# A change to a kernel

A Trainium2 kernel in raw Bass. Each change is traced through the code before it is run; then its result is given, and at the end why.

## The inputs

From the reference program:

~~~python
kernel_name = 'mk_xattn_seq_d1_seqx_r4_c5e457'
~~~

The reference program's inputs, by name, type and shape:

~~~text
x: float32 [4, 512, 512]
ctx_2048: float32 [4, 64, 512]
mask_Bx1xSxS2_ff0: float32 [4, 1, 512, 64]
L0_xattn_Wq: float32 [512, 512]
L0_xattn_bq: float32 [512]
L0_xattn_Wk: float32 [512, 128]
L0_xattn_bk: float32 [128]
L0_xattn_Wv: float32 [512, 128]
L0_xattn_bv: float32 [128]
L0_xattn_Wo: float32 [512, 512]
L0_xattn_bo: float32 [512]
L0_xattn_gamma: float32 [512]
L0_xattn_beta: float32 [512]
~~~

## The kernel

This version passes the check below. Parts that the changes do not touch are left out, as marked.

~~~python
from contextlib import ExitStack
import numpy as np
import concourse.bass as bass
from concourse import mybir
ALU = mybir.AluOpType
ACT = mybir.ActivationFunctionType
AX = mybir.AxisListType
F32 = mybir.dt.float32
F32R = mybir.dt.float32r
BF16 = mybir.dt.bfloat16
P = 128
B, L, S, D = 4, 512, 64, 512
NH, KVH = 32, 8
HD = D // NH
NC = D // P
HPC = NH // NC
KPC = KVH // NC
PAIRS = HPC // 2
GRP = NH // KVH
BLK = 32
NB = L // BLK
EPS = 1e-6
SCALE = 0.25
C_ID, C_HEAD = 0, P
C_HALF = C_HEAD + GRP
C_PART = C_HALF + 2
C_EARLY = C_PART + 1
C_MASK, C_SPREAD = C_EARLY, C_EARLY + P
C_MAX = C_SPREAD + NC * P
C_SUM = C_MAX + PAIRS * P
C_ALL = C_SUM + (NC + 2) * BLK
ITEMS = {
    "lead": ["Q0", "Q1", "Q2"],
    "first": ["Q3", "Q0", "Q1", "Q2", "R0", "R1", "R2", "R3"],
    "loop": ["Q3", "O0", "O1", "Q0", "Q1", "O2", "Q2", "O3", "R0", "R1", "R2", "R3"],
    "last": ["Q3", "O0", "O1", "O2", "O3", "R0", "R1", "R2", "R3"],
}
BEFORE = len(ITEMS["lead"]) + len(ITEMS["first"])
PER_LOOP = len(ITEMS["loop"])
def item(b, name, part):
    at = ITEMS[part].index(name)
    if part == "lead":
        return at
    if part == "first":
        return len(ITEMS["lead"]) + at
    return PER_LOOP * b - PER_LOOP + BEFORE + at
def bank_of(name, part):
    return item(1, name, part) % 2
def cross_attention(nc, x_t, x_n, ctx_t, mask_t, wq, bq, wk, bk, wv, bv, wo, bo, gamma, beta, consts, out):
    with ExitStack() as ctx:
        def sb(name, shape, dt=F32):
            return ctx.enter_context(nc.sbuf_tensor(name, shape, dt))
        def sem(name):
            return ctx.enter_context(nc.semaphore(name))
# ... lines 55 to 63 left out
        gamma_sb = sb("gamma_sb", [P, D])
        beta_sb = sb("beta_sb", [P, D])
# ... lines 66 to 69 left out
        xt_raw = sb("xt_raw", [P, NC, L])
# ... lines 71 to 91 left out
        o_sb = sb("o_sb", [P, NC, L])
# ... lines 93 to 95 left out
        o_hi = sb("o_hi", [P, NC, L], F32R)
        o_lo = sb("o_lo", [P, NC, L], F32R)
# ... lines 98 to 100 left out
        mean_var = sb("mean_var", [P, NC, 2])
        var_eps = sb("var_eps", [P, NC])
        rstd = sb("rstd", [P, NC])
        eps = sb("eps", [P, 1])
        neg_half = sb("neg_half", [P, 1])
        ps_s = ctx.enter_context(nc.psum_tensor("ps_s", [P, PAIRS, L], F32))
        ps_o = ctx.enter_context(nc.psum_tensor("ps_o", [P, L], F32))
        ps_z = ctx.enter_context(nc.psum_tensor("ps_z", [P, L], F32))
        ps_w = ctx.enter_context(nc.psum_tensor("ps_w", [P, 2, L], F32))
# ... lines 110 to 116 left out
        y_dma = [sem(f"y_dma{t}") for t in range(NC)]
# ... lines 118 to 121 left out
        zeroed = sem("zeroed")
# ... lines 123 to 157 left out
        item_done = sem("item_done")
        last_out_done = sem("last_out_done")
        q_read = sem("q_read")
        q_hi_done = sem("q_hi_done")
        norm_done = sem("norm_done")
        o_hi_ready = sem("o_hi_ready")
        o_lo_ready = sem("o_lo_ready")
        end_lo_ready = sem("end_lo_ready")
        res_ready = sem("res_ready")
        resid_done = sem("resid_done")
        stats_done = sem("stats_done")
        mean_done = sem("mean_done")
        gamma_done = sem("gamma_done")
        eps_done = sem("eps_done")
        rstd_done = sem("rstd_done")
        scaled = sem("scaled")
        y_ready = sem("y_ready")
# ... lines 175 to 237 left out
        def _(pe):
# ... lines 239 to 256 left out
            def spread_item(bt, c, bank, free=None, second=0):
                pe.wait_ge(rsum_ready, bt + 1 + second)
                if free:
                    pe.wait_ge(*free)
                sel = const_r[:, C_SPREAD - C_EARLY + c * P:C_SPREAD - C_EARLY + (c + 1) * P]
                mm(ps_w[:, bank, :], sel, rsum_parts[:, second, :], start=True, stop=True).then_inc(item_done, 1)
# ... lines 263 to 268 left out
            def out_item(bt, t, bank, free=None):
                if free:
                    pe.wait_ge(*free)
                pe.wait_ge(o_lo_ready, 4 * bt + 4)
                for c in range(NC):
                    last = out_products(ps_w[:, bank, :], c, t)
                last.then_inc(item_done, 1)
# ... lines 276 to 292 left out
            def shift(b, c):
                if isinstance(b, int) and b == 0 and c == 0:
                    pe.wait_ge(neg_pick_ready, 1)
                pe.wait_ge(max_ready, 4 * b + c + 1)
                for j in range(PAIRS):
                    last = mm(ps_s[:, j, :], neg_pick[:, j * P:(j + 1) * P], max_rows[:],
                              start=False, stop=True, skip_group_check=True)
                    if j % 2 == 1:
                        last.then_inc(shifted, 1)
            def outputs(b, c):
                i = 4 * b + c
                pe.wait_ge(exp_done, 2 * i + 2)
                if not (isinstance(i, int) and i == 0):
                    pe.wait_ge(o_copied, i)
                if c == 0:
                    pe.wait_ge(v_ready, b + 1)
                for j in range(PAIRS):
                    mm(ps_o[BLK * j:BLK * (j + 1), :], v_blk[:, KPC * c + j // 2, :, :], probs[:, c % 2, j, :],
                       start=True, stop=True)
# ... lines 312 to 321 left out
                              probs[:, c % 2, j, :], start=c == 0 or split and c == 3,
                              stop=c == NC - 1 or split and c == 2, skip_group_check=True)
                last.then_inc(pv_done, 1)
            def shift_with_values(b, c, before, split=False):
                last_step = (b, c - 1) if c else (b - 1, NC - 1)
                if before:
                    outputs(*last_step)
                shift(b, c)
                if not before:
                    outputs(*last_step)
                sums(*last_step, split)
            pe.wait_ge(k_in, 2 * 16)
            for k in range(NC):
                last = mm(ps_o[:, 0:B * S], wk_sb[:, k, :], ctx_sb[:, k, :], start=k == 0, stop=k == NC - 1)
            last.then_inc(kt_done, 1)
            def v_item(b):
                if b == 0:
                    pe.wait_ge(v_in, 2 * 16)
                if b == 2:
                    pe.wait_ge(v_copied, 1)
                for k in range(NC):
                    for h in range(2):
                        last = mm(ps_z[h * S:(h + 1) * S, b * P:(b + 1) * P], ctx_sb[:, k, b * S:(b + 1) * S],
                                  wv_sb[:, k, :], start=k == 0, stop=k == NC - 1)
                last.then_inc(v_done, 1)
# ... lines 347 to 365 left out
            def pair_of_steps(b, part):
                tail = part == "loop"
                if part == "lead":
                    v_item(0)
                    v_item(1)
                scores(b + 1, 0)
                q_item(b + 1, 1, bank_of("Q1", part), (resid_done, 4 * b - 2) if tail else None)
                if tail:
                    out_item(b - 1, 2, bank_of("O2", part))
                elif part == "lead":
                    v_item(2)
                if part == "lead":
                    shift(b + 1, 0)
                    v_item(3)
                else:
                    shift_with_values(b + 1, 0, before=not tail)
                scores(b + 1, 1)
                q_item(b + 1, 2, bank_of("Q2", part))
                if tail:
                    out_item(b - 1, 3, bank_of("O3", part), (resid_done, 4 * b - 1))
                if not tail:
                    outputs(b + 1, 0)
                shift(b + 1, 1)
                if tail:
                    outputs(b + 1, 0)
                if part != "lead":
                    spread_item(b, 0, bank_of("R0", part), (q_read, 4 * b + 7) if tail else None)
                sums(b + 1, 0)
                if part != "lead":
                    spread_item(b, 1, bank_of("R1", part), (resid_done, 4 * b) if tail else (q_read, 4 * b + 7))
                    spread_item(b, 2, bank_of("R2", part), (norm_done, 4 * b + 1))
                    spread_item(b, 3, bank_of("R3", part), (norm_done, 4 * b + 2))
            def iteration(b, part):
                tail = part != "first"
                scores(b, 2)
                q_item(b, 3, bank_of("Q3", part), (norm_done, 4 * b - 1) if tail else None)
                if tail:
                    out_item(b - 1, 0, bank_of("O0", part))
                shift_with_values(b, 2, before=not tail)
                scores(b, 3)
                if tail:
                    out_item(b - 1, 1, bank_of("O1", part))
                if part != "last":
                    q_item(b + 1, 0, bank_of("Q0", part), (resid_done, 4 * b - 3) if tail else None)
                else:
                    out_item(b - 1, 2, bank_of("O2", part), (resid_done, 4 * b - 3))
                shift_with_values(b, 3, before=not tail, split=part == "last")
                if part == "last":
                    out_item(b - 1, 3, bank_of("O3", part), (resid_done, 4 * b - 2))
                else:
                    pair_of_steps(b, part)
            pair_of_steps(-1, "lead")
            iteration(0, "first")
# ... lines 419 to 423 left out
            def start_tile(t):
                pe.wait_ge(res_ready, 4 * b + t + 1)
                mm(ps_s[:, t, :], const[:, C_ID:C_ID + P], xt_raw[:, t, :], start=True, stop=False, skip_group_check=True)
            pe.wait_ge(exp_done, 8 * B)
            start_tile(0)
            outputs(b, 3)
            sums(b, 3, split=True)
            spread_item(b, 0, bank_of("R0", "last"), (resid_done, 4 * b - 1))
            spread_item(b, 1, bank_of("R1", "last"), (resid_done, 4 * b))
            start_tile(1)
            spread_item(b, 2, bank_of("R2", "last"), (norm_done, 4 * b + 1))
            start_tile(2)
            start_tile(3)
            for c in range(NC):
                if c in (0, 3):
                    pe.wait_ge(end_lo_ready, 1 + c // 3)
                else:
                    pe.wait_ge(o_lo_ready, 4 * b + c)
                for t in range(NC):
                    last = out_products(ps_s[:, t, :], c, t, first=False)
                    if c == 3:
                        last.then_inc(last_out_done, 1)
                    if c == 2 and t == 0:
                        spread_item(b, 3, bank_of("R3", "last"), (norm_done, 4 * b + 2), second=1)
        @block.scalar
        def _(act):
            act.dma_start(wk_sb[:], wk.rearrange("(k p) n -> p k n", p=P)).then_inc(k_in, 16)
            for k in range(NC):
                act.dma_start(y[:, k, :], wq[k * P:(k + 1) * P, :]).then_inc(y_dma[k], 16)
            go = nc.scalar.activation
            def x_high(b, k):
# ... lines 455 to 460 left out
            def q_high(b, c, n, bank):
                act.wait_ge(item_done, n + 1)
                for h in range(2):
                    r = slice(h * 64, h * 64 + 64)
                    go(q_parts[r, c % 2, h, :], ps_w[r, bank, :], ACT.Identity,
                       bias=bq_sb[r, c:c + 1]).then_inc(q_hi_done, 1)
            def exps(b, c):
                for g in range(2):
                    act.wait_ge(shifted, 2 * (4 * b + c) + g + 1)
                    go(probs[:, c % 2, 2 * g:2 * g + 2, :], ps_s[:, 2 * g:2 * g + 2, :], ACT.Exp).then_inc(exp_done, 1)
            def copy_out(b, c, again):
                act.wait_ge(pv_done, 4 * b + c + 1)
                if again:
                    act.wait_ge(o_lo_ready, 4 * b - 4 + c + 1)
                go(o_sb[:, c, :], ps_o[:], ACT.Copy).then_inc(o_copied, 1)
            def rsum_high(b):
                act.wait_ge(z_read, b + 1)
                go(rsum_hi[:, 0, :], rsum[:, 0, :], ACT.Copy).then_inc(rsum_hi_done, 1)
            def o_high(bt, c):
                act.wait_ge(norm_done, 4 * bt + c + 1)
                go(o_hi[:, c, :], o_sb[:, c, :], ACT.Copy).then_inc(o_hi_ready, 1)
            def scale(bt, t):
                act.wait_ge(gamma_done, 4 * bt + t + 1)
                act.wait_ge(rstd_done, 4 * bt + t + 1)
                go(y[:, t, :], y[:, t, :], ACT.Copy, scale=rstd[:, t:t + 1]).then_inc(scaled, 1)
            act.wait_ge(zeroed, 4)
            go(var_eps[:, 0:1], eps[:], ACT.Exp)
            act.wait_ge(early_in, 16)
            go(pick.rearrange("p (h o d) -> p h o d", h=KVH, d=HD),
               const[:, C_ID:C_ID + P].rearrange("p (h o d) -> p h o d", h=KVH, o=1).broadcast_to([P, KVH, P // HD, HD]),
# ... lines 491 to 506 left out
            def pair_of_steps(b, part):
                tail = part == "loop"
                q_high(b + 1, 1, item(b, "Q1", part), bank_of("Q1", part))
                exps(b + 1, 0)
                if part != "lead":
                    copy_out(b, 3, again=tail)
                if tail:
                    scale(b - 1, 1)
                if part != "lead":
                    rsum_high(b)
                q_high(b + 1, 2, item(b, "Q2", part), bank_of("Q2", part))
                exps(b + 1, 1)
                if part != "lead":
                    o_high(b, 0)
                    o_high(b, 1)
                copy_out(b + 1, 0, again=part != "lead")
                if tail:
                    scale(b - 1, 2)
                if part != "lead":
                    o_high(b, 2)
                    o_high(b, 3)
                if tail:
                    scale(b - 1, 3)
            def iteration(b, part):
                tail = part != "first"
                q_high(b, 3, item(b, "Q3", part), bank_of("Q3", part))
                exps(b, 2)
                copy_out(b, 1, again=tail)
                if part != "last":
                    for k in range(NC):
                        x_high(b + 1, k)
                    act.wait_ge(scores_done, 8 * b + 8)
                    mask_round(b + 1)
                    q_high(b + 1, 0, item(b, "Q0", part), bank_of("Q0", part))
                exps(b, 3)
                copy_out(b, 2, again=tail)
                if tail:
                    scale(b - 1, 0)
                if part == "first":
                    for k in range(NC):
                        act.wait_ge(res_in[k], 16)
                        go(wo_hi[:, k, :], res_x[:, k, :], ACT.Copy).then_inc(wo_hi_ready, 1)
                if part != "last":
                    pair_of_steps(b, part)
            pair_of_steps(-1, "lead")
            iteration(0, "first")
            with act.Fori(1, B - 1) as b:
                iteration(b, "loop")
            iteration(B - 1, "last")
            copy_out(B - 1, 3, again=True)
            for c in range(3):
                o_high(B - 1, c)
            scale(B - 2, 1)
            o_high(B - 1, 3)
            scale(B - 2, 2)
            scale(B - 2, 3)
            for t in range(NC):
                scale(B - 1, t)
        @block.vector
        def _(dve):
            v = nc.vector
            def q_low(b, c, bank):
                for h in range(2):
                    r, o = slice(h * 64, h * 64 + 64), slice(64 - h * 64, 128 - h * 64)
                    dve.wait_ge(q_hi_done, 2 * (4 * b + c) + h + 1)
                    last = v.scalar_tensor_tensor(q_parts[o, c % 2, h, :], ps_w[r, bank, :], bq_sb[r, c:c + 1],
                                                  q_parts[r, c % 2, h, :].bitcast(F32), ALU.add, ALU.subtract)
                last.then_inc(q_read, 1)
# ... lines 575 to 603 left out
            def reciprocals(b, tile=None, chunks=NC, second=0):
                dve.wait_ge(pv_done, 4 * b + chunks)
                if tile:
                    dve.wait_ge(stats_done, 4 * tile[0] + tile[1] + 1)
                v.reciprocal(rsum[:, second, :], ps_z[:]).then_inc(z_read, 1)
                if tile:
                    mean_of(tile[1])
            def round_reciprocals(b, second):
                dve.wait_ge(z_read, b + 1 + second)
                v.tensor_copy(rsum_hi[:, second, :], rsum[:, second, :]).then_inc(rsum_hi_done, 1)
            def split_reciprocals(b, second=0):
                dve.wait_ge(rsum_hi_done, b + 1 + second)
                v.scalar_tensor_tensor(rsum_parts[:, second, :], rsum_hi[:, second, :].bitcast(F32),
                                       const[:, C_PART:C_PART + 1], rsum[:, second, :],
                                       ALU.mult, ALU.add).then_inc(rsum_ready, 1)
            def end_low(b, c):
                dve.wait_ge(o_hi_ready, 4 * b + c + 1)
                v.tensor_tensor(o_lo[:, c, :], o_sb[:, c, :], o_hi[:, c, :].bitcast(F32), ALU.subtract).then_inc(end_lo_ready, 1)
            def normalise(b, c, part, tile=None):
                dve.wait_ge(item_done, item(b, f"R{c}", part) + 1)
                dve.wait_ge(o_copied, 4 * b + c + 1)
                if tile:
                    dve.wait_ge(stats_done, 4 * tile[0] + tile[1] + 1)
                v.tensor_tensor(o_sb[:, c, :], ps_w[:, bank_of(f"R{c}", part), :], o_sb[:, c, :],
                                ALU.mult).then_inc(norm_done, 1)
                if tile:
                    mean_of(tile[1])
            def residual(bt, t, part, tile=None):
                dve.wait_ge(item_done, item(bt + 1, f"O{t}", part) + 1)
                dve.wait_ge(res_ready, 4 * bt + t + 1)
                dve.wait_ge(y_dma[t], 16 * (bt + 1))
                if tile:
                    dve.wait_ge(stats_done, 4 * tile[0] + tile[1] + 1)
                v.tensor_tensor(y[:, t, :], ps_w[:, bank_of(f"O{t}", part), :], res_x[:, t, :], ALU.add).then_inc(resid_done, 1)
                if tile:
                    mean_of(tile[1])
            def statistics(bt, t):
                dve.wait_ge(resid_done, 4 * bt + t + 1)
                v.bn_stats(stats[:, t, :], y[:, t, :]).then_inc(stats_done, 1)
            def mean_of(t):
                v.bn_aggr(mean_var[:, t, :], stats[:, t, :]).then_inc(mean_done, 1)
            def times_gamma(bt, t, src=y):
                dve.wait_ge(mean_done, 4 * bt + t + 1)
                if src is not y:
                    dve.wait_ge(y_dma[t], 16 * (bt + 1))
                v.scalar_tensor_tensor(y[:, t, :], src[:, t, :], mean_var[:, t, 0:1], gamma_sb[:],
                                       ALU.subtract, ALU.mult).then_inc(gamma_done, 1)
            def wq_split(k):
                dve.wait_ge(y_dma[k], 16)
                v.tensor_copy(wq_hi[:, k, :], y[:, k, :]).then_inc(wq_hi_ready, 1)
                dve.wait_ge(wq_hi_ready, k + 1)
# ... lines 655 to 660 left out
            def v_copy(half):
                dve.wait_ge(v_done, 2 * half + 2)
                b = slice(2 * half, 2 * half + 2)
                v.tensor_tensor(v_rows[:, b, :], ps_z[:].rearrange("p (b n) -> p b n", b=B)[:, b, :],
                                bv_sb[:].rearrange("p (o n) -> p o n", o=1).broadcast_to([P, 2, P]), ALU.add).then_inc(v_copied, 1)
# ... lines 666 to 681 left out
            def pair_of_steps(b, part):
                tail = part == "loop"
                if part == "lead":
                    dve.wait_ge(v_in, 2 * 16)
                    v_copy(0)
                maxima(b + 1, 0, (b - 1, 1) if tail else None)
                q_low(b + 1, 1, bank_of("Q1", part))
                if part == "lead":
                    v_copy(1)
                if tail:
                    times_gamma(b - 1, 1)
                    residual(b - 1, 2, part)
                    statistics(b - 1, 2)
                if part != "lead":
                    reciprocals(b, (b - 1, 2) if tail else None)
                maxima(b + 1, 1)
                if part != "lead":
                    split_reciprocals(b)
                q_low(b + 1, 2, bank_of("Q2", part))
                if part != "lead":
                    normalise(b, 0, part)
                if tail:
                    residual(b - 1, 3, part)
                if part != "lead":
                    normalise(b, 1, part)
                if tail:
                    statistics(b - 1, 3)
                    times_gamma(b - 1, 2)
                if part != "lead":
                    normalise(b, 2, part, (b - 1, 3) if tail else None)
                    normalise(b, 3, part)
                if tail:
                    times_gamma(b - 1, 3)
            def iteration(b, part):
                tail = part != "first"
                maxima(b, 2)
                q_low(b, 3, bank_of("Q3", part))
                if tail:
                    residual(b - 1, 0, part)
                    statistics(b - 1, 0)
                maxima(b, 3, (b - 1, 0) if tail else None)
                if part != "last":
                    mask_low(b + 1)
                if tail:
                    residual(b - 1, 1, part)
                    times_gamma(b - 1, 0)
                if part != "last":
                    q_low(b + 1, 0, bank_of("Q0", part))
                if tail:
                    statistics(b - 1, 1)
                if part != "last":
                    pair_of_steps(b, part)
            pair_of_steps(-1, "lead")
            iteration(0, "first")
            with dve.Fori(1, B - 1) as b:
                iteration(b, "loop")
            iteration(B - 1, "last")
            b = B - 1
            reciprocals(b, (b - 1, 1), chunks=3)
            round_reciprocals(b, 0)
            split_reciprocals(b, 0)
            residual(b - 1, 2, "last")
            residual(b - 1, 3, "last")
            normalise(b, 0, "last")
            normalise(b, 1, "last")
            end_low(b, 0)
            reciprocals(b, second=1)
            round_reciprocals(b, 1)
            normalise(b, 2, "last")
            split_reciprocals(b, 1)
            statistics(b - 1, 2)
            times_gamma(b - 1, 1)
            normalise(b, 3, "last", (b - 1, 2))
            statistics(b - 1, 3)
            dve.wait_ge(stats_done, 4 * b)
            end_low(b, 3)
            mean_of(3)
            times_gamma(b - 1, 2)
            times_gamma(b - 1, 3)
            for t in range(NC):
                dve.wait_ge(last_out_done, t + 1)
                if t:
                    dve.wait_ge(stats_done, 4 * b + t)
                v.bn_stats(stats[:, t, :], ps_s[:, t, :]).then_inc(stats_done, 1)
                if t:
                    mean_of(t - 1)
                    times_gamma(b, t - 1, src=ps_s)
            dve.wait_ge(stats_done, 4 * b + 4)
            mean_of(3)
            times_gamma(b, 3, src=ps_s)
            for t in (1, 2, 3):
                dve.wait_ge(scaled, 4 * b + t + 1)
                v.tensor_tensor(y[:, t, :], y[:, t, :], beta_sb[:], ALU.add).then_inc(end_y_ready, 1)
        @block.gpsimd
        def _(pool):
# ... lines 777 to 787 left out
            def v_blocks(b):
                src = v_rows[:, b, :] if isinstance(b, int) else v_rows[:, bass.ds(b, 1), :].rearrange("p o n -> p (o n)")
                half = const[:, C_HALF:C_HALF + 2].rearrange("p (o h r) -> p o h r", o=1, r=1).broadcast_to([P, KVH, 2, HD])
                gp.tensor_tensor(v_blk[:], src.rearrange("p (k o d) -> p k o d", k=KVH, o=1).broadcast_to([P, KVH, 2, HD]),
                                 half, ALU.mult).then_inc(v_ready, 1)
            def x_low(b, k):
                pool.wait_ge(x_hi_ready, 4 * b + k + 1)
                gp.tensor_tensor(x_lo[:, k, :], xt_raw[:, k, :], x_hi[:, k, :].bitcast(F32), ALU.subtract).then_inc(x_lo_ready, 1)
            def o_low(bt, c):
                pool.wait_ge(o_hi_ready, 4 * bt + c + 1)
                gp.tensor_tensor(o_lo[:, c, :], o_sb[:, c, :], o_hi[:, c, :].bitcast(F32), ALU.subtract).then_inc(o_lo_ready, 1)
            def add_bo(bt, t, place=res_x):
                if place is res_x:
                    pool.wait_ge(res_in[t], 16 * (bt + 2))
                else:
                    pool.wait_ge(last_x_in[t], 16)
                gp.tensor_tensor(place[:, t, :], place[:, t, :], bo_sb[:], ALU.add).then_inc(res_ready, 1)
            def inv_std(bt, t):
                m = 4 * bt + t + 1
                pool.wait_ge(mean_done, m)
                gp.tensor_tensor(var_eps[:, t:t + 1], mean_var[:, t, 1:2], eps[:], ALU.add).then_inc(eps_done, 1)
                pool.wait_ge(eps_done, m)
                gp.tensor_tensor(rstd[:, t:t + 1], var_eps[:, t:t + 1], neg_half[:], ALU.pow).then_inc(rstd_done, 1)
            def add_beta(bt, t):
                pool.wait_ge(scaled, 4 * bt + t + 1)
                gp.tensor_tensor(y[:, t, :], y[:, t, :], beta_sb[:], ALU.add).then_inc(y_ready, 1)
            gp.memset(max_cols[:], 0.0).then_inc(zeroed, 1)
            gp.memset(oth_max[:], 0.0).then_inc(zeroed, 1)
            gp.memset(eps[:], EPS).then_inc(zeroed, 1)
            gp.memset(neg_half[:], -0.5).then_inc(zeroed, 1)
            for k in range(NC):
                x_low(0, k)
            pool.wait_ge(early_in, 16)
            for c in range(NC):
                if c % 2 == 0:
                    pool.wait_ge(rep_copied_a, 1 + c // 2)
                    pool.wait_ge(rep_copied_d, 1 + c // 2)
                if c == 2:
                    pool.wait_ge(v_copied, 1)
                    v_blocks(0)
                k_blocks(0, c)
            pool.wait_ge(v_copied, 2)
            pool.wait_ge(zeroed, 4)
            pool.wait_ge(vec_in, 3 * 16)
            def blocks(b, c):
                pool.wait_ge(scores_done, 8 * b + 2 * c + 2)
                k_blocks(b + 1, c)
            def pair_of_steps(b, part):
                tail = part == "loop"
                blocks(b, 2)
                if tail:
                    inv_std(b - 1, 1)
                    add_beta(b - 1, 1)
                pool.wait_ge(pv_done, 4 * b + 4)
                v_blocks(b + 1)
                if tail:
                    inv_std(b - 1, 2)
                blocks(b, 3)
                o_low(b, 0)
                if tail:
                    inv_std(b - 1, 3)
                for c in range(1, NC):
                    o_low(b, c)
                if tail:
                    add_beta(b - 1, 2)
                    add_beta(b - 1, 3)
            def iteration(b, part):
                tail = part != "first"
                if tail:
                    add_bo(b - 1, 0)
                    add_bo(b - 1, 1)
                if part != "last":
                    blocks(b, 0)
                if part != "last":
                    for k in range(NC):
                        x_low(b + 1, k)
                    blocks(b, 1)
                if tail:
                    add_bo(b - 1, 2)
                    add_bo(b - 1, 3)
                    inv_std(b - 1, 0)
                if part == "last":
                    for t in range(NC):
                        add_bo(b, t, xt_raw)
                if tail:
                    add_beta(b - 1, 0)
                else:
                    for k in range(NC):
                        pool.wait_ge(wo_hi_ready, k + 1)
                        gp.tensor_tensor(wo_lo[:, k, :], res_x[:, k, :], wo_hi[:, k, :].bitcast(F32),
                                         ALU.subtract).then_inc(wo_lo_ready, 1)
                if part != "last":
                    pair_of_steps(b, part)
            iteration(0, "first")
            with pool.Fori(1, B - 1) as b:
                iteration(b, "loop")
            iteration(B - 1, "last")
            b = B - 1
            inv_std(b - 1, 1)
            o_low(b, 1)
            o_low(b, 2)
            inv_std(b - 1, 2)
            inv_std(b - 1, 3)
            for t in (1, 2, 3):
                add_beta(b - 1, t)
            inv_std(b, 0)
            inv_std(b, 1)
            add_beta(b, 0)
# ... lines 896 to 905 left out
    for part in range(2):
# ... lines 907 to 927 left out
def kernel(x, ctx_2048, mask_Bx1xSxS2_ff0, L0_xattn_Wq, L0_xattn_bq, L0_xattn_Wk, L0_xattn_bk, L0_xattn_Wv,
# ... lines 929 to 951 left out
    args = {name: nc.dram_tensor(name, a.shape, mybir.dt.from_np(a.dtype), kind="ExternalInput").ap()
            for name, a in arrays.items()}
    out = nc.dram_tensor("out", (B * L, D), F32, kind="ExternalOutput").ap()
# ... lines 955 to 958 left out
~~~

## The check

Each version is built for the chip and then run in the instruction-level simulator with its race detector on. The run must end, and the outputs must be finite and agree with the reference within bounds. A version can fail by a data race, a semaphore race, a deadlock, NaN or inf, wrong values, a read of memory that it has not written, or a refusal by the build. The simulator fills memory that was never written with NaN and refuses most reads of bytes that still belong to an earlier tile. The race detector takes semaphore waits and drains, with what follows from them, as order. Queue order serves between TensorE's matmuls and transposes, except in the row-tile case below; on another engine it does not order a compute instruction's write after an earlier compute instruction's read, whatever the distance. It also counts as data races, when nothing orders them, two engines on one PSUM bank and 32-partition quadrant, reads included; two matmuls from different row tiles of one tiling mode into one bank and quadrant; and two Pool instructions in which different Q7 cores both read or both write the same 16 partitions, the cores being counted from each operand's start partition. A wait on an engine's compute instruction covers its earlier compute instructions. Most reads of SBUF or PSUM bytes last written under another tensor's name are refused, padding included.

## Change 1, to the kernel above

~~~diff
--- before.py
+++ after.py
@@ -31,9 +31,9 @@
 C_ALL = C_SUM + (NC + 2) * BLK
 ITEMS = {
     "lead": ["Q0", "Q1", "Q2"],
-    "first": ["Q3", "Q0", "Q1", "Q2", "R0", "R1", "R2", "R3"],
-    "loop": ["Q3", "O0", "O1", "Q0", "Q1", "O2", "Q2", "O3", "R0", "R1", "R2", "R3"],
-    "last": ["Q3", "O0", "O1", "O2", "O3", "R0", "R1", "R2", "R3"],
+    "first": ["Q3", "Q0", "Q1", "Q2", "R0", "R1", "R2"],
+    "loop": ["P3", "Q3", "O0", "Q0", "Q1", "O1", "Q2", "O2", "O3", "R0", "R1", "R2"],
+    "last": ["P3", "Q3", "O0", "O1", "O2", "R0", "O3", "R1", "R2", "R3"],
 }
 BEFORE = len(ITEMS["lead"]) + len(ITEMS["first"])
 PER_LOOP = len(ITEMS["loop"])
@@ -101,8 +101,11 @@
         mean_var = sb("mean_var", [P, NC, 2])
         var_eps = sb("var_eps", [P, NC])
         rstd = sb("rstd", [P, NC])
+        mean_rstd = sb("mean_rstd", [P, NC])
+        neg_shift = sb("neg_shift", [P, NC])
         eps = sb("eps", [P, 1])
         neg_half = sb("neg_half", [P, 1])
+        neg_one = sb("neg_one", [P, 1])
         ps_s = ctx.enter_context(nc.psum_tensor("ps_s", [P, PAIRS, L], F32))
         ps_o = ctx.enter_context(nc.psum_tensor("ps_o", [P, L], F32))
         ps_z = ctx.enter_context(nc.psum_tensor("ps_z", [P, L], F32))
@@ -162,12 +165,14 @@
         norm_done = sem("norm_done")
         o_hi_ready = sem("o_hi_ready")
         o_lo_ready = sem("o_lo_ready")
-        end_lo_ready = sem("end_lo_ready")
         res_ready = sem("res_ready")
         resid_done = sem("resid_done")
         stats_done = sem("stats_done")
         mean_done = sem("mean_done")
         gamma_done = sem("gamma_done")
+        product_done = sem("product_done")
+        shift_done = sem("shift_done")
+        gamma_mul = sem("gamma_mul")
         eps_done = sem("eps_done")
         rstd_done = sem("rstd_done")
         scaled = sem("scaled")
@@ -322,14 +327,6 @@
                               probs[:, c % 2, j, :], start=c == 0 or split and c == 3,
                               stop=c == NC - 1 or split and c == 2, skip_group_check=True)
                 last.then_inc(pv_done, 1)
-            def shift_with_values(b, c, before, split=False):
-                last_step = (b, c - 1) if c else (b - 1, NC - 1)
-                if before:
-                    outputs(*last_step)
-                shift(b, c)
-                if not before:
-                    outputs(*last_step)
-                sums(*last_step, split)
             pe.wait_ge(k_in, 2 * 16)
             for k in range(NC):
                 last = mm(ps_o[:, 0:B * S], wk_sb[:, k, :], ctx_sb[:, k, :], start=k == 0, stop=k == NC - 1)
@@ -369,50 +366,59 @@
                     v_item(0)
                     v_item(1)
                 scores(b + 1, 0)
-                q_item(b + 1, 1, bank_of("Q1", part), (resid_done, 4 * b - 2) if tail else None)
-                if tail:
-                    out_item(b - 1, 2, bank_of("O2", part))
+                q_item(b + 1, 1, bank_of("Q1", part), (resid_done, 4 * b - 3) if tail else None)
+                if tail:
+                    out_item(b - 1, 1, bank_of("O1", part))
                 elif part == "lead":
                     v_item(2)
+                else:
+                    outputs(b, 3)
+                shift(b + 1, 0)
+                if tail:
+                    outputs(b, 3)
                 if part == "lead":
-                    shift(b + 1, 0)
                     v_item(3)
                 else:
-                    shift_with_values(b + 1, 0, before=not tail)
+                    sums(b, 3)
                 scores(b + 1, 1)
                 q_item(b + 1, 2, bank_of("Q2", part))
                 if tail:
-                    out_item(b - 1, 3, bank_of("O3", part), (resid_done, 4 * b - 1))
-                if not tail:
+                    out_item(b - 1, 2, bank_of("O2", part), (resid_done, 4 * b - 2))
+                else:
                     outputs(b + 1, 0)
                 shift(b + 1, 1)
                 if tail:
                     outputs(b + 1, 0)
+                    out_item(b - 1, 3, bank_of("O3", part), (q_read, 4 * b + 7))
                 if part != "lead":
-                    spread_item(b, 0, bank_of("R0", part), (q_read, 4 * b + 7) if tail else None)
+                    spread_item(b, 0, bank_of("R0", part), (resid_done, 4 * b - 1) if tail else None)
                 sums(b + 1, 0)
                 if part != "lead":
                     spread_item(b, 1, bank_of("R1", part), (resid_done, 4 * b) if tail else (q_read, 4 * b + 7))
                     spread_item(b, 2, bank_of("R2", part), (norm_done, 4 * b + 1))
-                    spread_item(b, 3, bank_of("R3", part), (norm_done, 4 * b + 2))
             def iteration(b, part):
                 tail = part != "first"
                 scores(b, 2)
+                if tail:
+                    spread_item(b - 1, 3, bank_of("P3", part), (norm_done, 4 * b - 2))
                 q_item(b, 3, bank_of("Q3", part), (norm_done, 4 * b - 1) if tail else None)
+                outputs(b, 1)
+                shift(b, 2)
+                sums(b, 1)
+                scores(b, 3)
                 if tail:
                     out_item(b - 1, 0, bank_of("O0", part))
-                shift_with_values(b, 2, before=not tail)
-                scores(b, 3)
-                if tail:
+                if part == "last":
                     out_item(b - 1, 1, bank_of("O1", part))
+                else:
+                    q_item(b + 1, 0, bank_of("Q0", part))
+                if not tail:
+                    outputs(b, 2)
+                shift(b, 3)
+                if tail:
+                    outputs(b, 2)
+                sums(b, 2, split=part == "last")
                 if part != "last":
-                    q_item(b + 1, 0, bank_of("Q0", part), (resid_done, 4 * b - 3) if tail else None)
-                else:
-                    out_item(b - 1, 2, bank_of("O2", part), (resid_done, 4 * b - 3))
-                shift_with_values(b, 3, before=not tail, split=part == "last")
-                if part == "last":
-                    out_item(b - 1, 3, bank_of("O3", part), (resid_done, 4 * b - 2))
-                else:
                     pair_of_steps(b, part)
             pair_of_steps(-1, "lead")
             iteration(0, "first")
@@ -424,26 +430,24 @@
             def start_tile(t):
                 pe.wait_ge(res_ready, 4 * b + t + 1)
                 mm(ps_s[:, t, :], const[:, C_ID:C_ID + P], xt_raw[:, t, :], start=True, stop=False, skip_group_check=True)
+            out_item(b - 1, 2, bank_of("O2", "last"), (resid_done, 4 * b - 3))
             pe.wait_ge(exp_done, 8 * B)
             start_tile(0)
             outputs(b, 3)
             sums(b, 3, split=True)
-            spread_item(b, 0, bank_of("R0", "last"), (resid_done, 4 * b - 1))
-            spread_item(b, 1, bank_of("R1", "last"), (resid_done, 4 * b))
-            start_tile(1)
-            spread_item(b, 2, bank_of("R2", "last"), (norm_done, 4 * b + 1))
-            start_tile(2)
-            start_tile(3)
+            spread_item(b, 0, bank_of("R0", "last"), (resid_done, 4 * b - 2))
+            out_item(b - 1, 3, bank_of("O3", "last"), (resid_done, 4 * b - 1))
+            spread_item(b, 1, bank_of("R1", "last"), (norm_done, 4 * b + 1))
+            for t in (1, 2, 3):
+                start_tile(t)
+            spread_item(b, 2, bank_of("R2", "last"), (resid_done, 4 * b))
             for c in range(NC):
-                if c in (0, 3):
-                    pe.wait_ge(end_lo_ready, 1 + c // 3)
-                else:
-                    pe.wait_ge(o_lo_ready, 4 * b + c)
+                pe.wait_ge(o_lo_ready, 4 * b + c + 1)
                 for t in range(NC):
                     last = out_products(ps_s[:, t, :], c, t, first=False)
                     if c == 3:
                         last.then_inc(last_out_done, 1)
-                    if c == 2 and t == 0:
+                    if c == 1 and t == 0:
                         spread_item(b, 3, bank_of("R3", "last"), (norm_done, 4 * b + 2), second=1)
         @block.scalar
         def _(act):
@@ -479,8 +483,12 @@
             def o_high(bt, c):
                 act.wait_ge(norm_done, 4 * bt + c + 1)
                 go(o_hi[:, c, :], o_sb[:, c, :], ACT.Copy).then_inc(o_hi_ready, 1)
+            def standardise(bt, t):
+                act.wait_ge(shift_done, 4 * bt + t + 1)
+                go(y[:, t, :], y[:, t, :], ACT.Identity, scale=rstd[:, t:t + 1],
+                   bias=neg_shift[:, t:t + 1]).then_inc(scaled, 1)
             def scale(bt, t):
-                act.wait_ge(gamma_done, 4 * bt + t + 1)
+                act.wait_ge(gamma_done, t + 1)
                 act.wait_ge(rstd_done, 4 * bt + t + 1)
                 go(y[:, t, :], y[:, t, :], ACT.Copy, scale=rstd[:, t:t + 1]).then_inc(scaled, 1)
             act.wait_ge(zeroed, 4)
@@ -511,26 +519,28 @@
                 if part != "lead":
                     copy_out(b, 3, again=tail)
                 if tail:
-                    scale(b - 1, 1)
+                    standardise(b - 1, 0)
                 if part != "lead":
                     rsum_high(b)
                 q_high(b + 1, 2, item(b, "Q2", part), bank_of("Q2", part))
                 exps(b + 1, 1)
+                if tail:
+                    standardise(b - 1, 1)
                 if part != "lead":
                     o_high(b, 0)
                     o_high(b, 1)
                 copy_out(b + 1, 0, again=part != "lead")
-                if tail:
-                    scale(b - 1, 2)
                 if part != "lead":
                     o_high(b, 2)
-                    o_high(b, 3)
-                if tail:
-                    scale(b - 1, 3)
+                if tail:
+                    standardise(b - 1, 2)
+                    standardise(b - 1, 3)
             def iteration(b, part):
                 tail = part != "first"
                 q_high(b, 3, item(b, "Q3", part), bank_of("Q3", part))
                 exps(b, 2)
+                if tail:
+                    o_high(b - 1, 3)
                 copy_out(b, 1, again=tail)
                 if part != "last":
                     for k in range(NC):
@@ -540,8 +550,6 @@
                     q_high(b + 1, 0, item(b, "Q0", part), bank_of("Q0", part))
                 exps(b, 3)
                 copy_out(b, 2, again=tail)
-                if tail:
-                    scale(b - 1, 0)
                 if part == "first":
                     for k in range(NC):
                         act.wait_ge(res_in[k], 16)
@@ -553,13 +561,13 @@
             with act.Fori(1, B - 1) as b:
                 iteration(b, "loop")
             iteration(B - 1, "last")
+            standardise(B - 2, 0)
             copy_out(B - 1, 3, again=True)
-            for c in range(3):
+            standardise(B - 2, 1)
+            for c in range(NC):
                 o_high(B - 1, c)
-            scale(B - 2, 1)
-            o_high(B - 1, 3)
-            scale(B - 2, 2)
-            scale(B - 2, 3)
+            standardise(B - 2, 2)
+            standardise(B - 2, 3)
             for t in range(NC):
                 scale(B - 1, t)
         @block.vector
@@ -616,15 +624,14 @@
                 v.scalar_tensor_tensor(rsum_parts[:, second, :], rsum_hi[:, second, :].bitcast(F32),
                                        const[:, C_PART:C_PART + 1], rsum[:, second, :],
                                        ALU.mult, ALU.add).then_inc(rsum_ready, 1)
-            def end_low(b, c):
-                dve.wait_ge(o_hi_ready, 4 * b + c + 1)
-                v.tensor_tensor(o_lo[:, c, :], o_sb[:, c, :], o_hi[:, c, :].bitcast(F32), ALU.subtract).then_inc(end_lo_ready, 1)
-            def normalise(b, c, part, tile=None):
-                dve.wait_ge(item_done, item(b, f"R{c}", part) + 1)
+            def normalise(b, c, part, tile=None, own=False):
+                n, bank = (item(b + 1, "P3", part), bank_of("P3", part)) if c == 3 and not own else \
+                    (item(b, f"R{c}", part), bank_of(f"R{c}", part))
+                dve.wait_ge(item_done, n + 1)
                 dve.wait_ge(o_copied, 4 * b + c + 1)
                 if tile:
                     dve.wait_ge(stats_done, 4 * tile[0] + tile[1] + 1)
-                v.tensor_tensor(o_sb[:, c, :], ps_w[:, bank_of(f"R{c}", part), :], o_sb[:, c, :],
+                v.tensor_tensor(o_sb[:, c, :], ps_w[:, bank, :], o_sb[:, c, :],
                                 ALU.mult).then_inc(norm_done, 1)
                 if tile:
                     mean_of(tile[1])
@@ -642,11 +649,10 @@
                 v.bn_stats(stats[:, t, :], y[:, t, :]).then_inc(stats_done, 1)
             def mean_of(t):
                 v.bn_aggr(mean_var[:, t, :], stats[:, t, :]).then_inc(mean_done, 1)
-            def times_gamma(bt, t, src=y):
+            def times_gamma(bt, t):
                 dve.wait_ge(mean_done, 4 * bt + t + 1)
-                if src is not y:
-                    dve.wait_ge(y_dma[t], 16 * (bt + 1))
-                v.scalar_tensor_tensor(y[:, t, :], src[:, t, :], mean_var[:, t, 0:1], gamma_sb[:],
+                dve.wait_ge(y_dma[t], 16 * (bt + 1))
+                v.scalar_tensor_tensor(y[:, t, :], ps_s[:, t, :], mean_var[:, t, 0:1], gamma_sb[:],
                                        ALU.subtract, ALU.mult).then_inc(gamma_done, 1)
             def wq_split(k):
                 dve.wait_ge(y_dma[k], 16)
@@ -684,51 +690,44 @@
                 if part == "lead":
                     dve.wait_ge(v_in, 2 * 16)
                     v_copy(0)
-                maxima(b + 1, 0, (b - 1, 1) if tail else None)
+                maxima(b + 1, 0, (b - 1, 0) if tail else None)
                 q_low(b + 1, 1, bank_of("Q1", part))
                 if part == "lead":
                     v_copy(1)
                 if tail:
-                    times_gamma(b - 1, 1)
+                    residual(b - 1, 1, part)
+                    statistics(b - 1, 1)
+                if part != "lead":
+                    reciprocals(b, (b - 1, 1) if tail else None)
+                maxima(b + 1, 1)
+                q_low(b + 1, 2, bank_of("Q2", part))
+                if part != "lead":
+                    split_reciprocals(b)
+                if tail:
                     residual(b - 1, 2, part)
                     statistics(b - 1, 2)
-                if part != "lead":
-                    reciprocals(b, (b - 1, 2) if tail else None)
-                maxima(b + 1, 1)
-                if part != "lead":
-                    split_reciprocals(b)
-                q_low(b + 1, 2, bank_of("Q2", part))
+                    residual(b - 1, 3, part, (b - 1, 2))
                 if part != "lead":
                     normalise(b, 0, part)
                 if tail:
-                    residual(b - 1, 3, part)
+                    statistics(b - 1, 3)
                 if part != "lead":
                     normalise(b, 1, part)
-                if tail:
-                    statistics(b - 1, 3)
-                    times_gamma(b - 1, 2)
-                if part != "lead":
                     normalise(b, 2, part, (b - 1, 3) if tail else None)
-                    normalise(b, 3, part)
-                if tail:
-                    times_gamma(b - 1, 3)
             def iteration(b, part):
                 tail = part != "first"
                 maxima(b, 2)
+                if tail:
+                    normalise(b - 1, 3, part)
                 q_low(b, 3, bank_of("Q3", part))
+                maxima(b, 3)
                 if tail:
                     residual(b - 1, 0, part)
-                    statistics(b - 1, 0)
-                maxima(b, 3, (b - 1, 0) if tail else None)
                 if part != "last":
                     mask_low(b + 1)
-                if tail:
-                    residual(b - 1, 1, part)
-                    times_gamma(b - 1, 0)
-                if part != "last":
                     q_low(b + 1, 0, bank_of("Q0", part))
                 if tail:
-                    statistics(b - 1, 1)
+                    statistics(b - 1, 0)
                 if part != "last":
                     pair_of_steps(b, part)
             pair_of_steps(-1, "lead")
@@ -737,27 +736,22 @@
                 iteration(b, "loop")
             iteration(B - 1, "last")
             b = B - 1
+            residual(b - 1, 1, "last", (b - 1, 0))
+            statistics(b - 1, 1)
             reciprocals(b, (b - 1, 1), chunks=3)
             round_reciprocals(b, 0)
             split_reciprocals(b, 0)
             residual(b - 1, 2, "last")
-            residual(b - 1, 3, "last")
             normalise(b, 0, "last")
-            normalise(b, 1, "last")
-            end_low(b, 0)
             reciprocals(b, second=1)
             round_reciprocals(b, 1)
-            normalise(b, 2, "last")
+            residual(b - 1, 3, "last")
+            normalise(b, 1, "last")
             split_reciprocals(b, 1)
             statistics(b - 1, 2)
-            times_gamma(b - 1, 1)
-            normalise(b, 3, "last", (b - 1, 2))
+            normalise(b, 2, "last", (b - 1, 2))
             statistics(b - 1, 3)
-            dve.wait_ge(stats_done, 4 * b)
-            end_low(b, 3)
-            mean_of(3)
-            times_gamma(b - 1, 2)
-            times_gamma(b - 1, 3)
+            normalise(b, 3, "last", (b - 1, 3), own=True)
             for t in range(NC):
                 dve.wait_ge(last_out_done, t + 1)
                 if t:
@@ -765,10 +759,10 @@
                 v.bn_stats(stats[:, t, :], ps_s[:, t, :]).then_inc(stats_done, 1)
                 if t:
                     mean_of(t - 1)
-                    times_gamma(b, t - 1, src=ps_s)
+                    times_gamma(b, t - 1)
             dve.wait_ge(stats_done, 4 * b + 4)
             mean_of(3)
-            times_gamma(b, 3, src=ps_s)
+            times_gamma(b, 3)
             for t in (1, 2, 3):
                 dve.wait_ge(scaled, 4 * b + t + 1)
                 v.tensor_tensor(y[:, t, :], y[:, t, :], beta_sb[:], ALU.add).then_inc(end_y_ready, 1)
@@ -808,6 +802,19 @@
                 gp.tensor_tensor(var_eps[:, t:t + 1], mean_var[:, t, 1:2], eps[:], ALU.add).then_inc(eps_done, 1)
                 pool.wait_ge(eps_done, m)
                 gp.tensor_tensor(rstd[:, t:t + 1], var_eps[:, t:t + 1], neg_half[:], ALU.pow).then_inc(rstd_done, 1)
+            def moments(bt, t):
+                m = 4 * bt + t + 1
+                inv_std(bt, t)
+                pool.wait_ge(rstd_done, m)
+                gp.tensor_tensor(mean_rstd[:, t:t + 1], mean_var[:, t, 0:1], rstd[:, t:t + 1], ALU.mult).then_inc(product_done, 1)
+                pool.wait_ge(product_done, m)
+                gp.tensor_tensor(neg_shift[:, t:t + 1], mean_rstd[:, t:t + 1], neg_one[:], ALU.mult).then_inc(shift_done, 1)
+            def gamma_beta(bt, t):
+                m = 4 * bt + t + 1
+                pool.wait_ge(scaled, m)
+                gp.tensor_tensor(y[:, t, :], y[:, t, :], gamma_sb[:], ALU.mult).then_inc(gamma_mul, 1)
+                pool.wait_ge(gamma_mul, m)
+                gp.tensor_tensor(y[:, t, :], y[:, t, :], beta_sb[:], ALU.add).then_inc(y_ready, 1)
             def add_beta(bt, t):
                 pool.wait_ge(scaled, 4 * bt + t + 1)
                 gp.tensor_tensor(y[:, t, :], y[:, t, :], beta_sb[:], ALU.add).then_inc(y_ready, 1)
@@ -815,6 +822,7 @@
             gp.memset(oth_max[:], 0.0).then_inc(zeroed, 1)
             gp.memset(eps[:], EPS).then_inc(zeroed, 1)
             gp.memset(neg_half[:], -0.5).then_inc(zeroed, 1)
+            gp.memset(neg_one[:], -1.0).then_inc(zeroed, 1)
             for k in range(NC):
                 x_low(0, k)
             pool.wait_ge(early_in, 16)
@@ -827,7 +835,7 @@
                     v_blocks(0)
                 k_blocks(0, c)
             pool.wait_ge(v_copied, 2)
-            pool.wait_ge(zeroed, 4)
+            pool.wait_ge(zeroed, 5)
             pool.wait_ge(vec_in, 3 * 16)
             def blocks(b, c):
                 pool.wait_ge(scores_done, 8 * b + 2 * c + 2)
@@ -836,60 +844,65 @@
                 tail = part == "loop"
                 blocks(b, 2)
                 if tail:
-                    inv_std(b - 1, 1)
-                    add_beta(b - 1, 1)
+                    moments(b - 1, 0)
+                    gamma_beta(b - 1, 0)
                 pool.wait_ge(pv_done, 4 * b + 4)
                 v_blocks(b + 1)
                 if tail:
-                    inv_std(b - 1, 2)
+                    moments(b - 1, 1)
                 blocks(b, 3)
+                if tail:
+                    gamma_beta(b - 1, 1)
+                    moments(b - 1, 2)
                 o_low(b, 0)
-                if tail:
-                    inv_std(b - 1, 3)
-                for c in range(1, NC):
-                    o_low(b, c)
-                if tail:
-                    add_beta(b - 1, 2)
-                    add_beta(b - 1, 3)
+                o_low(b, 1)
+                if tail:
+                    moments(b - 1, 3)
+                o_low(b, 2)
+                if tail:
+                    gamma_beta(b - 1, 2)
+                    gamma_beta(b - 1, 3)
             def iteration(b, part):
                 tail = part != "first"
                 if tail:
                     add_bo(b - 1, 0)
-                    add_bo(b - 1, 1)
                 if part != "last":
                     blocks(b, 0)
+                if tail:
+                    o_low(b - 1, 3)
                 if part != "last":
                     for k in range(NC):
                         x_low(b + 1, k)
                     blocks(b, 1)
                 if tail:
-                    add_bo(b - 1, 2)
-                    add_bo(b - 1, 3)
-                    inv_std(b - 1, 0)
-                if part == "last":
-                    for t in range(NC):
-                        add_bo(b, t, xt_raw)
-                if tail:
-                    add_beta(b - 1, 0)
+                    for t in (1, 2, 3):
+                        add_bo(b - 1, t)
                 else:
                     for k in range(NC):
                         pool.wait_ge(wo_hi_ready, k + 1)
                         gp.tensor_tensor(wo_lo[:, k, :], res_x[:, k, :], wo_hi[:, k, :].bitcast(F32),
                                          ALU.subtract).then_inc(wo_lo_ready, 1)
-                if part != "last":
+                if part == "last":
+                    for t in range(NC):
+                        add_bo(b, t, xt_raw)
+                else:
                     pair_of_steps(b, part)
             iteration(0, "first")
             with pool.Fori(1, B - 1) as b:
                 iteration(b, "loop")
             iteration(B - 1, "last")
             b = B - 1
-            inv_std(b - 1, 1)
+            moments(b - 1, 0)
+            moments(b - 1, 1)
+            gamma_beta(b - 1, 0)
+            o_low(b, 0)
             o_low(b, 1)
+            moments(b - 1, 2)
             o_low(b, 2)
-            inv_std(b - 1, 2)
-            inv_std(b - 1, 3)
+            moments(b - 1, 3)
+            o_low(b, 3)
             for t in (1, 2, 3):
-                add_beta(b - 1, t)
+                gamma_beta(b - 1, t)
             inv_std(b, 0)
             inv_std(b, 1)
             add_beta(b, 0)
~~~

### Trace

1. Hunks in order.
 - ITEMS: "first" loses R3; "loop" gains P3 and reorders; "last" becomes P3,Q3,O0,O1,O2,R0,O3,R1,R2,R3. BEFORE = 3+7 = 10, PER_LOOP = 12.
 - SBUF: `mean_rstd`, `neg_shift`, `neg_one` added, a few bytes per partition.
 - Semaphores: `end_lo_ready` removed; `product_done`, `shift_done`, `gamma_mul` added.
 - PE: `shift_with_values` inlined; Q, O and R items moved; chunk 3's spread deferred to the next iteration as P3; the final section reordered.
 - Act: `standardise` replaces `scale` before the last batch; `o_high(b-1,3)` deferred; the tail reordered.
 - DVE: `end_low` dropped; `normalise` reads P3; `times_gamma` only for the last batch; mean slots moved.
 - Pool: `neg_one` memset, `zeroed` 5, `moments`, `gamma_beta`, `o_low` reordered.

2. Does PE issue order match ITEMS? Loop: P3,Q3,O0,Q0 in `iteration`, then Q1,O1,Q2,O2,O3,R0,R1,R2: a match. Last: P3,Q3,O0,O1, then O2,R0,O3,R1,R2, and R3 at `c == 1 and t == 0`: a match. Item numbers are 12b-2+at in the loop: 10..21, 22..33, and last is 34..43. PER_LOOP is even, so bank = item mod 2 throughout.

3. Bank reuse in `ps_w`, loop trip b, the items named below, each against the item two before it.
 - P3 (bank 0) follows R1 of b-1: `norm_done` 4b-2, right. Q3 follows R2: 4b-1, right.
 - O0 follows P3: `o_lo_ready` 4b needs `o_low(b-1,3)`, which needs `norm_done` 4b; closed.
 - Q0 has no wait now and follows Q3. `scores(b,3)` precedes it and must use the q_parts that `q_low(b,3)` wrote; the body of `scores` is left out.
 - Q1 follows O0: `resid_done` 4b-3. O2 follows O1: 4b-2. O3 follows Q2: `q_read` 4b+7. R0 follows O2: 4b-1. R1 follows O3: 4b. R2 follows R0: `norm_done` 4b+1. All agree.
 - Last, b=3: O2 after O0 waits for 9, R0 after O1 for 10, O3 after O2 for 11, R1 after R0 for 13, R2 after O3 for 12, R3 after R1 for 14. All agree.

4. Is P3's `rsum_parts[:, 0, :]` overwritten early? `split_reciprocals(b)` follows `normalise(b-1,3)` on DVE, which waited for P3's `item_done`. That orders the write after the read.

5. New statistics path: `moments` makes rstd, mean*rstd and its negation, each behind a Pool wait. `standardise` gives y*rstd - mean*rstd, which fits ScalarE's func(scale*in+bias) with [P,1] operands. `gamma_beta` waits for `scaled`, then `gamma_mul`. `neg_one` is memset and Pool waits `zeroed` 5. mean_done order is 0,1,2,3: in the loop through `maxima` (its body partly left out), `reciprocals`, `residual` 3 and `normalise` 2. `gamma_done` now counts only the last batch, and `scale` waits for t+1; consistent.

6. Is `mean_var` rewritten in the final loop before Pool has read batch 2's? `last_out_done` follows PE's `o_lo_ready` 16, so `o_low(3,3)`, which comes after `moments(2,3)` on Pool. Ordered. In loop trips, `residual` waits `y_dma[t]`, which follows the store and thus the earlier moments, provided the left-out store waits for `y_ready`.

7. Deadlock in the tail? DVE `residual(2,1)` feeds R0 (10); `residual(2,2)` feeds O3 (11); `normalise(3,0)` feeds R1; `residual(2,3)` feeds R2. Pool `o_low(3,1)` precedes `moments(2,2)`, whose mean comes in `normalise(3,2)` after R2, ahead of PE's output products. R3 is issued after chunk 1's first product, which needs only `o_low(3,1)`. No cycle is found in the printed lines.

8. `o_hi` and `o_lo` are single buffers, `[P, NC, L]`. When may batch b's chunk overwrite batch b-1's? Every `out_item(b-1,t)` calls `out_products` for all c, so even O3 of b-1 needs chunk 0 of the old data. (`out_products` is partly left out, but its c argument and the wait `o_lo_ready, 4 * bt + 4` show use of all four chunks.) In loop trips `o_high(b,0)` waits `norm_done` 4b+1, hence `normalise(b,0)`, hence R0's `item_done`. R0 is issued after O3 in "loop". The Trainium skill's TensorE page says matmuls start and complete in program order, so O3 has finished reading. Safe in the loop.

9. The same question for "last", where R0 now precedes O3. PE issues `spread_item(b, 0, bank_of("R0", "last"), ...)` and only then `out_item(b - 1, 3, bank_of("O3", "last"), (resid_done, 4 * b - 1))`. R0 is item 39 and O3 item 40.
 - DVE: `normalise(3,0,"last")` waits `item_done` 40, met by R0, and raises `norm_done` to 13.
 - Act: `o_high(3,0)` waits `norm_done` 13 and writes `o_hi[:, 0, :]`.
 - PE meanwhile: O3 needs `resid_done` 11, from `residual(2,2)`, which stands just before `normalise(3,0)` on DVE. Its products then read `o_hi[:, 0, :]` of batch 2.

10. Does another Act wait order O3 before that write? Ahead of `o_high(3,0)` come `standardise(2,0)` (shift_done 9), `copy_out(3,3)` (pv_done 16 from `sums(3,3)`, before R0; o_lo_ready 12) and `standardise(2,1)` (shift_done 10, from mean_done 10 in the first `reciprocals`). All can be met without O3. The first DVE wait on O3 is `residual(2,3)`, item_done 41, placed after `normalise(3,0)` and the second `reciprocals`. Nothing orders O3's read against the write. The old "last" order had O3 before R0, so the old R0 wait did close it.

11. `o_low(3,0)` on Pool likewise rewrites `o_lo[:, 0, :]` after o_hi_ready 13, with Pool's other waits (mean_done 10, scaled 9) independent of O3. Chunk 1 is safe: `normalise(3,1)` waits R1, issued after O3, and DVE waited O3 in `residual(2,3)`.

12. Weighing: bank reuse, counts and new operands hold as far as printed. The unordered pair is O3's read of chunk 0 of `o_hi`/`o_lo` of batch 2 against `o_high(3,0)` and `o_low(3,0)`. The missing order exists on every schedule, and the detector would be expected to report it before any wrong values are compared. The forecast is a data race.

Verdict before the run: it fails with a data race (chance of passing: 6 in 100).

### Result

The version failed with a data race.

~~~text
RaceCondition: Single-core race (core 0)
WRITE(o_hi) without proper synchronization with prior op READ(o_hi) which is PE instruction #776, but this WRITE is only synchronized with PE instructions through #774.
Prior Instruction I-1048 :  PE Matmult out=[dt.float32@ps_w_set:[[1024, 128], [1, 512]]] in=[dt.float32r@wo_lo_set:[[2048, 128], [1, 512]], dt.float32r@o_hi_set+384:[[2048, 128], [1, 128]]] start_tensor_calc=False stop_tensor_calc=False tile_size=(128, 128) tile_position=(0, 0) 
Current Instruction I-1420 : ACT Activation wait:S[norm_done]>=13 out=[dt.float32r@o_hi_set:[[2048, 128], [1, 512]]] in=[dt.float32@o_sb_set:[[2048, 128], [1, 512]], 0, 1, 0] func=ActivationFunctionType.Copy  update:S[o_hi_ready]++1
~~~

## Trying a fix

Steps 9 to 11 found it. I-1420 is `o_high(3, 0)`, released by `norm_done` 13; I-1048, PE #776, is O3's `wo_lo` product reading `o_hi` at offset 384, chunk 0, tile 3. The missing wait is `item_done` 41, O3 being item 40.

~~~diff
--- before.py
+++ after.py
@@ -565,4 +565,5 @@
             copy_out(B - 1, 3, again=True)
             standardise(B - 2, 1)
+            act.wait_ge(item_done, item(B - 1, "O3", "last") + 1)
             for c in range(NC):
                 o_high(B - 1, c)
~~~

The wait puts O3's reads of both buffers before the four `o_high` writes, and through `o_hi_ready` before Pool's `o_low` writes. O3 needs `resid_done` 11, and `residual(2, 2)` stands ahead of `normalise(3, 0)`, so no cycle arises. Later `item_done` increments follow O3 in PE order. The remaining risk is a second fault in the rearranged tail or in left-out lines, such as the store or the input reloads; it looks modest. Chance of passing: 84 in 100.

The patched version passed the check.

The pass confirms that the wait orders `O3`'s reads ahead of the last batch's `o_high` writes, and that no further fault stops the check; the patched version was not run on a chip. It cures the fault and keeps the change's item order. It gives up the overlap of `o_high(3, 0)` with `O3`. Moving `residual(b - 1, 3, "last")` ahead of `normalise(b, 0, "last")` on DVE is another place, untried.

## Why change 1 failed

The rule that decides the case comes from the check: a wait on an engine's compute instruction covers its earlier compute instructions, not its later ones. Before the change `O3` preceded `R0` in "last", so the wait for `R0` covered its reads too. A chip would be exposed: the Trainium skill's architecture overview says that engines run in parallel and synchronise only through semaphores, so `O3` could multiply batch 3's values.

The trace in hindsight. Steps 9 and 10 decided it, and both hold. Step 8's claim that every output tile uses chunk 0 leaned on `out_products`, whose body is not printed; the message settles it for `O3` and `o_hi`.

Step 11's second hazard, on `o_lo[:, 0, :]`, was not reported by the run. It follows from the same missing order if `O3` reads `o_lo[:, 0, :]`, which rests on the left-out body of `out_products`. In the patched version `o_low(3,0)` waits for `o_hi_ready` 13, which now comes after `O3`.

The lines behind `Q0`'s bank reuse (step 3), `maxima` (step 5) and the store (step 6) stayed unread; the patched version's pass found no fault there.

To carry over. When a reorder moves one instruction behind another on the same engine, list the waits on the other one that used to cover the moved instruction. Then check that each access which relied on those waits to follow the moved instruction's reads or writes is still ordered after them in some way.
